# Two gated cross-attention layers with quantised and butterfly feed-forward blocks

A Trainium2 kernel in raw Bass, and a series of changes to it. Each change is traced through the code, then its result is given.

The kernel runs 16 batches through two layers, segment A and segment B, and every compute engine follows the order set by `schedule`: segment A of batch `i` is interleaved with segment B of batch `i - 1`. Before the loop the weights are prepared: Vector quantises the segment A feed-forward weights, and Pool, Tensor, Scalar and Vector fold the butterfly factors into `wexp` and `wcon`. Sync loads most inputs and stores the outputs, Tensor multiplies and transposes into eight PSUM banks, Scalar evacuates banks and applies table functions, Vector does normalisation, softmax and residuals, and Pool does reciprocal roots and rotary sums. All order across engines comes from named semaphores, most of whose thresholds in the batch loop grow with the batch index, and the `Steps` class counts increments for the Vector engine's waits on its own results. Some buffers serve twice, such as `kbd1`, whose memory holds `bf_y` during preparation.

## The inputs

The reference program's inputs, by name, type and shape:

~~~text
x: float32 [16, 256, 256]
ctx_1024: float32 [16, 77, 256]
_lenS2: int32 [16]
mask_1x1xSxS2_bk0: bool [1, 1, 256, 77]
g_xattn: float32 [2]
g_ffn: float32 [2]
L0_xattn_W_q: float32 [256, 256]
L0_xattn_W_k: float32 [256, 256]
L0_xattn_W_v: float32 [256, 256]
L0_xattn_W_o: float32 [256, 256]
L0_ffn_w_gate: float32 [704, 256]
L0_ffn_w_up: float32 [704, 256]
L0_ffn_w_down: float32 [256, 704]
L1_xattn_ln_g: float32 [256]
L1_xattn_ln_b: float32 [256]
L1_xattn_Wq: float32 [256, 1024]
L1_xattn_bq: float32 [1024]
L1_xattn_Wk: float32 [256, 1024]
L1_xattn_bk: float32 [1024]
L1_xattn_Wv: float32 [256, 1024]
L1_xattn_bv: float32 [1024]
L1_xattn_Wo: float32 [1024, 256]
L1_xattn_bo: float32 [256]
L1_ffn_W_exp: float32 [256, 1024]
L1_ffn_b_exp: float32 [1024]
L1_ffn_up_weights: float32 [10, 512, 2, 2]
L1_ffn_up_bias: float32 [1024]
L1_ffn_down_weights: float32 [10, 512, 2, 2]
L1_ffn_W_con: float32 [1024, 256]
L1_ffn_b_con: float32 [256]
L1_ffn_down_bias: float32 [256]
~~~

## The kernel

This version passes the check below. Parts that the changes do not touch are left out, as marked.

~~~python
from contextlib import ExitStack
import concourse.bass as bass
from concourse import mybir
P = 128
F32 = mybir.dt.float32
BF16 = mybir.dt.bfloat16
I32 = mybir.dt.int32
U8 = mybir.dt.uint8
ALU = mybir.AluOpType
ACT = mybir.ActivationFunctionType
AX_X = mybir.AxisListType.X
B, S, D = 16, 256, 256
K = 77
T, C = S // P, D // P
H = 16
DK0, DK1 = D // H, 64
I0 = 704
BLK = 16
HB = I0 // 2
IC = (I0 + P - 1) // P
IR = I0 - (IC - 1) * P
H1 = H * DK1
M1 = H1 // P
G = 4
F1 = 1024
MF = F1 // P
LO = 7
EPS = 1e-5
SC0, SC1 = DK0 ** -0.5, DK1 ** -0.5
NEG0, NEG1 = -1.0e9, -1.0e30
MAGIC = 1.5 * 2.0 ** 22
EXPO = 0x7F800000
BANKS = [(0, 6), (6, 11), (11, 16)]
def bc(ap, dim, n):
    wide = ap.unsqueeze(dim)
    shape = list(wide.shape)
    shape[dim] = n
    return wide.broadcast_to(tuple(shape))
class Steps:
    def __init__(self, eng, sem, per):
        self.eng, self.sem, self.per, self.base, self.n = eng, sem, per, 0, 0
    def batch(self, i):
        self.base, self.n = self.per * i, 0
    def did(self, ins):
        ins.then_inc(self.sem, 1)
        self.n += 1
    def sync(self):
        self.eng.wait_ge(self.sem, self.base + self.n)
    def end(self):
        assert self.n == self.per, (self.sem.name, self.n)
def flamingo_kernel(nc, x, ctxt, lens, mask, g_xattn, g_ffn, w_q0, w_k0, w_v0, w_o0, w_gate, w_up, w_down,
                    ln_g, ln_b, w_q1, b_q1, w_k1, b_k1, w_v1, b_v1, w_o1, b_o1,
                    w_exp, b_exp, up_w, up_b, dn_w, w_con, b_con, dn_b,
                    ident_c, identb_c, rope_c, head16_c, head32_c, kidx_c, out):
    es = ExitStack()
    with es:
        def sb(name, shape, dt=F32):
            return es.enter_context(nc.sbuf_tensor(name, list(shape), dt))
        def pb(name):
            return es.enter_context(nc.psum_tensor(name, [P, 512], F32))
        def sem(name):
            return es.enter_context(nc.semaphore(name))
        ident = sb("ident", [P, P])
        identb = sb("identb", [P, P], BF16)
        onesb = sb("onesb", [1, P], BF16)
        rope = sb("rope", [P, 2, S])
        head16 = sb("head16", [P, 8])
        head32 = sb("head32", [P, 4])
        kidx = sb("kidx", [1, K])
        half = sb("half", [P, 2])
        gates = sb("gates", [P, 4])
        tg = sb("tg", [P, 4])
        mask_u8 = sb("mask_u8", [P, T, K], U8)
        mask_f = sb("mask_f", [P, T, K])
# ... lines 75 to 114 left out
        AB = sb("AB", [P, 7552])
# ... lines 116 to 136 left out
        ctx_b = sb("ctx_b", [K, D])
        cn = sb("cn", [K, D])
        cT_b = sb("cT_b", [P, C, K])
        len_i = sb("len_i", [1, 1], I32)
        len_f = sb("len_f", [1, 1])
        lrow = sb("lrow", [1, K], BF16)
        kbd1_ = sb("kbd1", [P, 2 * G * 4 * K])
        kbd1 = kbd1_[:, :].rearrange("p (e g n) -> p e g n", e=2, g=G)
        v1 = sb("v1", [K, H, DK1 + 1])
        mx1 = sb("mx1", [P, T, H])
        rl1 = sb("rl1", [P, 2, 4])
        st_b = sb("st_b", [P, T, 6])
        mv_b = sb("mv_b", [P, T, 2])
        ve_b = sb("ve_b", [P, T])
        rs_b = sb("rs_b", [P, T])
        BB = sb("BB", [P, 10248])
# ... lines 153 to 158 left out
        o1 = BB[:, 6560:8608].rearrange("p (t n) -> p t n", t=T)
        oT1 = BB[:, 8608:9632].rearrange("p (m n) -> p m n", m=M1)
        bf_lo = [BB[:, 0:1024], BB[:, 1024:2048]]
        bf_t = [BB[:, 2048 + 512 * n:2560 + 512 * n] for n in range(4)]
        bf_w = [BB[:, 4096:6144], BB[:, 6144:8192]]
        wexpT = BB[:, 8192:8192 + MF * (D + 1)].rearrange("p (m n) -> p m n", m=MF)
        bf_y = kbd1_[:, 0:MF * (D + 1)].rearrange("p (m n) -> p m n", m=MF)
        bf_h = sb("bf_h", [P, 2, D + 1])
        bf_hw = sb("bf_hw", [P, 2, 3, 4, 4])
        A = [pb(f"psA{n}") for n in range(4)]
        Bk = [pb(f"psB{n}") for n in range(4)]
        ld_const, ld_w0, ld_fp4, ld_w1, ld_bf = (sem(n) for n in ("ld_const", "ld_w0", "ld_fp4", "ld_w1", "ld_bf"))
        ld_bfw = [sem("ld_bfw0"), sem("ld_bfw1")]
        xa_in, ctxa_in, ctxb_in, y_out = (sem(n) for n in ("xa_in", "ctxa_in", "ctxb_in", "y_out"))
        c_half, c_onesb, c_tanh, c_mask, c_fill, c_spare = (sem(n) for n in (
            "c_half", "c_onesb", "c_tanh", "c_mask", "c_fill", "c_spare"))
        pre_dve, pre_q, pre_ps, pre_T = (sem(n) for n in ("pre_dve", "pre_q", "pre_ps", "pre_T"))
        bf_pool, bf_free, bf_L, bf_ps, bf_ev, bf_hi, bf_step = (sem(n) for n in (
            "bf_pool", "bf_free", "bf_L", "bf_ps", "bf_ev", "bf_hi", "bf_step"))
        class Named:
            pass
        a, b = Named(), Named()
        for n in ("ve", "rstd", "xn", "T_ps", "xT", "c_ps", "cT", "q_ps", "k_ps", "v_ps", "qT", "kbd", "v",
                  "s_ps", "sub", "p", "pt_ps", "pt", "o_ps", "o", "ot_ps", "ot", "y_ps", "x1",
                  "gu_ps", "th", "h", "hq", "hqT_ps", "hqT", "d_ps", "x2", "step"):
            a.__dict__[n] = sem("a_" + n)
        for n in ("ve", "rstd", "xn", "cn", "T_ps", "xT", "c_ps", "cT", "xr", "x3r", "k_ps", "kt", "kr", "kbd", "v_ps", "v",
                  "len", "q_ps", "t", "q", "s_ps", "sub", "p", "pt_ps", "pt", "o_ps", "o", "ot_ps", "ot", "y_ps", "x3",
                  "e_ps", "g", "c2_ps", "y", "step"):
            b.__dict__[n] = sem("b_" + n)
        nc_ = nc
        block = es.enter_context(nc.Block())
        def schedule(seg, between=None):
            for f in seg["A"]:
                f(0)
            if between:
                between()
            with seg["eng"].Fori(1, B) as i:
                j = i - 1
                sa, s_b = seg["A"], seg["B"]
                sa[0](i); s_b[0](j); s_b[1](j); sa[1](i); s_b[2](j); sa[2](i); s_b[3](j); sa[3](i)
                s_b[4](j); sa[4](i); sa[5](i); s_b[5](j); s_b[6](j); sa[6](i); s_b[7](j)
            for f in seg["B"]:
                f(B - 1)
        @block.sync
        def _(sp):
            sp.dma_start(xa[:, :, :], x[0].rearrange("(t p) d -> p t d", p=P)).then_inc(xa_in, 16)
            sp.dma_start(ctx_a[:, :], ctxt[0]).then_inc(ctxa_in, 16)
            for dst, src in ((ident, ident_c), (identb, identb_c), (head16, head16_c), (head32, head32_c), (kidx, kidx_c)):
                sp.dma_start(dst[:, :], src).then_inc(ld_const, 16)
            sp.dma_start(rope[:, :, :], rope_c).then_inc(ld_const, 16)
            sp.dma_start(mask_u8[:, :, :], mask[0, 0].rearrange("(t p) k -> p t k", p=P)).then_inc(ld_const, 16)
            for n, gsrc in enumerate((g_xattn, g_ffn)):
                sp.dma_start(gates[:, 2 * n:2 * n + 2], gsrc.partition_broadcast(P)).then_inc(ld_const, 16)
            for dst, src in ((wq0, w_q0), (wk0, w_k0), (wv0, w_v0), (wo0, w_o0)):
                sp.dma_start(dst[:, :, :], src.rearrange("(c p) n -> p c n", p=P)).then_inc(ld_w0, 16)
            for dst, src in ((wq1, w_q1), (wk1, w_k1), (wv1, w_v1), (wo1, w_o1)):
                sp.dma_start(dst[:, :, :], src.rearrange("(c p) n -> p c n", p=P)).then_inc(ld_w1, 16)
            for dst, src in ((lng, ln_g), (lnb, ln_b)):
                sp.dma_start(dst[:, :], src.rearrange("(c p) -> p c", p=P), allow_slow_non_contiguous=True).then_inc(ld_w1, 16)
            for dst, src in ((bq1, b_q1), (bk1, b_k1)):
                sp.dma_start(dst[:, :, :], src.rearrange("(g p e) -> p g e", p=P, e=2)).then_inc(ld_w1, 16)
            sp.dma_start(bv1[:, :], b_v1.partition_broadcast(K)).then_inc(ld_w1, 16)
            for dst, src in ((add1, b_o1), (bcon, b_con), (dnb, dn_b)):
                sp.dma_start(dst[:, :], src.partition_broadcast(P)).then_inc(ld_w1, 16)
            def seg_a(i):
                sp.wait_ge(a.x1, 2 * i)
                sp.dma_start(xa[:, :, :], x[i].rearrange("(t p) d -> p t d", p=P)).then_inc(xa_in, 16)
                sp.wait_ge(a.c_ps, i)
                sp.dma_start(ctx_a[:, :], ctxt[i]).then_inc(ctxa_in, 16)
            def seg_b(j, first=False):
                if not first:
                    sp.wait_ge(b.cn, j)
                    sp.wait_ge(b.len, j)
                sp.dma_start(ctx_b[:, :], ctxt[j]).then_inc(ctxb_in, 16)
                sp.dma_start(len_i[:, :], lens.rearrange("(b o) -> b o", o=1)[j].unsqueeze(0)).then_inc(ctxb_in, 16)
            def store(j):
                sp.wait_ge(b.y, 2 * j + 2)
                sp.dma_start(out[j].rearrange("(t p) d -> p t d", p=P), yo[:, :, :]).then_inc(y_out, 16)
            seg_b(0, first=True)
            for n, (w, s) in enumerate([(up_w, s) for s in range(LO)] + [(dn_w, s) for s in range(LO - 1, -1, -1)]):
                if n >= 2:
                    sp.wait_ge(bf_free, n - 1)
                sp.dma_start(bf_w[n % 2], w[s].rearrange("k r c -> (k r c)").partition_broadcast(P)
                             ).then_inc(ld_bfw[n % 2], 16)
            with sp.Fori(1, B) as i:
                seg_a(i)
                seg_b(i)
                store(i - 1)
            store(B - 1)
            sp.wait_ge(y_out, 16 * B + 16)
        @block.gpsimd
        def _(pool):
            nc.gpsimd.memset(half[:, :], -0.5).then_inc(c_half, 1)
            pool.wait_ge(c_half, 1)
            def rsqrt(s, n, i, per, out_, in_, rows=P, cols=T):
                pool.wait_ge(s.ve, per * i + n)
                nc.gpsimd.tensor_tensor(out_[0:rows, 0:cols], in_[0:rows, 0:cols], half[0:rows, 0:cols],
                                        ALU.pow).then_inc(s.rstd, 1)
            state = {"n": 0}
            def link(ins):
                state["n"] += 1
                ins.then_inc(bf_pool, 1)
            def sync():
                pool.wait_ge(bf_pool, state["n"])
            def butterfly(u, order):
                L = bf_lo[u]
                if u == 0:
                    pool.wait_ge(ld_const, 16 * 9)
                for m in range(MF):
                    link(nc.gpsimd.tensor_copy(L[:, m * P:(m + 1) * P], ident[:, :]))
                sync()
                for n, s in enumerate(order):
                    st = 2 ** s
                    k = LO * u + n
                    pool.wait_ge(ld_bfw[k % 2], 16 * (k // 2 + 1))
                    v = L.rearrange("p (n e s) -> p n e s", e=2, s=st)
                    w = bf_w[k % 2].rearrange("p (n s r) -> p n s r", s=st, r=4)
                    t = [z.rearrange("p (n s) -> p n s", s=st) for z in bf_t]
                    cross = (1, 2) if u == 0 else (2, 1)
                    va, vb = v[:, :, 0, :], v[:, :, 1, :]
                    link(nc.gpsimd.tensor_tensor(t[0], va, w[:, :, :, 0], ALU.mult))
                    link(nc.gpsimd.tensor_tensor(t[1], vb, w[:, :, :, cross[0]], ALU.mult))
                    link(nc.gpsimd.tensor_tensor(t[2], va, w[:, :, :, cross[1]], ALU.mult))
                    state["n"] += 1
                    nc.gpsimd.tensor_tensor(t[3], vb, w[:, :, :, 3], ALU.mult).then_inc(bf_pool, 1)
                    sync()
                    nc.gpsimd.tensor_tensor(va, t[0], t[1], ALU.add).then_inc(bf_free, 1)
                    link(nc.gpsimd.tensor_tensor(vb, t[2], t[3], ALU.add))
                    pool.wait_ge(bf_free, u * LO + n + 1)
                    sync()
                link(nc.gpsimd.tensor_copy(bf_t[0][:, 0:1], L[:, 0:1]))
                sync()
                nc.gpsimd.tensor_copy(bf_t[1][:, 0:1], L[:, 1:2]).then_inc(bf_L, 1)
            butterfly(0, range(LO))
            def prep():
                butterfly(1, range(LO - 1, -1, -1))
                pool.wait_ge(bf_ps, 16)
                pool.wait_ge(c_tanh, 1)
                pool.wait_ge(ld_w1, 16 * 12)
                link(nc.gpsimd.tensor_tensor(dnb[:, :], dnb[:, :], bcon[:, :], ALU.add))
                link(nc.gpsimd.tensor_scalar(add1[:, :], add1[:, :], tg[:, 1:2], None, ALU.mult))
                sync()
                link(nc.gpsimd.tensor_scalar(add2[:, :], dnb[:, :], tg[:, 3:4], None, ALU.mult))
                sync()
            def a_norm0(i):
                rsqrt(a, 1, i, 2, rs_a, ve_a)
            def a_norm1(i):
                rsqrt(a, 2, i, 2, rs_a, ve_a)
            def b_norm(j):
                rsqrt(b, 1, j, 3, rs_b, ve_b, K, 1)
                rsqrt(b, 2, j, 3, rs_b, ve_b)
                pool.wait_ge(a.x2, 2 * j + 2)
                nc.gpsimd.tensor_tensor(xr[:, :, :], xb[:, :, :], bc(add1[:, :], 1, T), ALU.add).then_inc(b.xr, 1)
            def b_kv(j):
                pool.wait_ge(b.kt, j + 1)
                nc.gpsimd.tensor_tensor(kt[:, 0], kt[:, 2], kt[:, 3], ALU.subtract).then_inc(b.kr, 1)
                nc.gpsimd.tensor_tensor(kt[:, 1], kt[:, 4], kt[:, 5], ALU.add).then_inc(b.kr, 1)
                pool.wait_ge(b.kr, 2 * j + 2)
                nc.gpsimd.tensor_tensor(kbd1.rearrange("p e g (h k) -> p (e g) h k", k=K),
                                        bc(kt[:, 0:2].rearrange("p e g k -> p (e g) k"), 2, 4),
                                        bc(bc(head32[:, :], 2, K), 1, 8), ALU.mult).then_inc(b.kbd, 1)
            def b_q(j):
                for g in range(G):
                    pool.wait_ge(b.t, G * j + g + 1)
                    nc.gpsimd.tensor_tensor(q1[:, 0, g, :], rt[:, g % 2, 0], rt[:, g % 2, 1], ALU.subtract)
                    nc.gpsimd.tensor_tensor(q1[:, 1, g, :], rt[:, g % 2, 2], rt[:, g % 2, 3],
                                            ALU.add).then_inc(b.q, 1)
            def b_norm2(j):
                rsqrt(b, 3, j, 3, rs_b, ve_b)
                pool.wait_ge(b.x3, 2 * j + 2)
                nc.gpsimd.tensor_tensor(x3r[:, :, :], x3[:, :, :], bc(add2[:, :], 1, T), ALU.add).then_inc(b.x3r, 1)
            def idle(i):
                pass
# ... lines 333 to 335 left out
        def _(act):
            act.dma_start(raw_d[:, :, :], w_down.rearrange("(c p) n -> p c n", p=P)).then_inc(ld_fp4, 16)
            for dst, src in ((raw_g, w_gate), (raw_u, w_up)):
                act.dma_start(dst[:, 0:IC - 1, :], src[0:(IC - 1) * P].rearrange("(m p) n -> p m n", p=P)).then_inc(ld_fp4, 16)
                act.dma_start(dst[0:IR, IC - 1, :], src[(IC - 1) * P:I0]).then_inc(ld_fp4, 16)
            act.dma_start(wexp[:, :, :], w_exp.rearrange("(c p) n -> p c n", p=P)).then_inc(ld_bf, 16)
            act.dma_start(wcon[:, :, :], w_con.rearrange("(m p) n -> p m n", p=P)).then_inc(ld_bf, 16)
            act.dma_start(wexpT[:, :, D:D + 1], b_exp.rearrange("(m p o) -> p m o", p=P, o=1), allow_slow_non_contiguous=True).then_inc(ld_bf, 16)
            act.dma_start(upb[:, :], up_b.rearrange("(m p) -> p m", p=P), allow_slow_non_contiguous=True).then_inc(ld_bf, 16)
            for u, w in enumerate((up_w, dn_w)):
                for s in range(3):
                    act.dma_start(bf_hw[:, u, s], w[LO + s].rearrange("(q p) r c -> p q (r c)", p=P)).then_inc(ld_bf, 16)
            act.wait_ge(ld_const, 16 * 9)
            nc.scalar.activation(tg[:, :], gates[:, :], ACT.Tanh).then_inc(c_tanh, 1)
            def copy(dst, src, s):
                nc.scalar.activation(dst, src, ACT.Copy).then_inc(s, 1)
            for n in range(6):
                act.wait_ge(pre_ps, n + 1)
                bank = (A + Bk)[n]
# ... lines 355 to 366 left out
            def prep():
                act.wait_ge(ld_bf, 16 * 10)
                for n in range(4):
                    act.wait_ge(bf_ps, n + 1)
                    copy(wexpT[:, 2 * n:2 * n + 2, 0:D], Bk[n][:, :].rearrange("p (m n) -> p m n", m=2), bf_ev)
                for m in range(MF):
                    act.wait_ge(bf_ps, 4 + m + 1)
                    copy(bf_y[:, m, :], Bk[m % 4][:, 0:D + 1], bf_ev)
                for n in range(4):
                    act.wait_ge(bf_ps, 12 + n + 1)
                    copy(wexp[:, n // 2, (n % 2) * 512:(n % 2) * 512 + 512], Bk[n][:, :], bf_ev)
                for n in range(4):
                    act.wait_ge(bf_ps, 16 + n + 1)
                    copy(wcon[:, 2 * n:2 * n + 2, :], Bk[n][:, :].rearrange("p (m n) -> p m n", m=2), bf_ev)
                act.wait_ge(bf_hi, 1)
            def a_proj(i):
                act.wait_ge(a.T_ps, 2 * i + 1)
                copy(xT_a[:, :, :], A[0][:, :].rearrange("p (c n) -> p c n", c=C), a.xT)
                act.wait_ge(a.c_ps, i + 1)
# ... lines 386 to 394 left out
            def a_exp(i):
                exps(a, pa, SC0, i)
# ... lines 397 to 426 left out
            def b_norm(j):
                act.wait_ge(ld_w1, 16 * 12)
                act.wait_ge(b.c_ps, j + 1)
                for c in range(C):
                    last = nc.scalar.activation(cT_b[:, c, :], Bk[1][:, c * K:(c + 1) * K], ACT.Identity,
                                                bias=lnb[:, c:c + 1], scale=lng[:, c:c + 1])
                last.then_inc(b.cT, 1)
                act.wait_ge(b.T_ps, 2 * j + 1)
                for c in range(C):
                    last = nc.scalar.activation(xT_b[:, c, :], Bk[0][:, c * S:(c + 1) * S], ACT.Identity,
                                                bias=lnb[:, c:c + 1], scale=lng[:, c:c + 1])
                last.then_inc(b.xT, 1)
            def b_exp_(j):
                exps(b, pbf, SC1, j)
            def b_pt(j):
                evac_pt(b, ptB, Bk[3], Bk[0], j, 0)
                evac_pt(b, ptB, Bk[3], Bk[0], j, 1)
            def b_out(j):
                for t in range(T):
                    act.wait_ge(b.ot_ps, T * j + t + 1)
                    nc.scalar.activation(oT1[:, 0:4, :], Bk[3][:, :].rearrange("p (m n) -> p m n", m=4), ACT.Copy)
                    copy(oT1[:, 4:8, :], Bk[0][:, :].rearrange("p (m n) -> p m n", m=4), b.ot)
            def b_ffn(j):
                act.wait_ge(b.T_ps, 2 * j + 2)
                copy(xT_b[:, :, :], Bk[3][:, :].rearrange("p (c n) -> p c n", c=C), b.xT)
                for n in range(4):
                    act.wait_ge(b.e_ps, 4 * j + n + 1)
                    for m in (2 * n, 2 * n + 1):
                        last = nc.scalar.activation(gT[:, m, :], Bk[n][:, (m % 2) * S:(m % 2) * S + S], ACT.Gelu,
# ... lines 456 to 461 left out
        @block.tensor
        def _(pe):
            def mm(out_, lhsT, rhs, start, stop):
                return nc.tensor.matmul(out_, lhsT, rhs, start=start, stop=stop, skip_group_check=True)
            def tr(out_, in_, rows=P):
                return nc.tensor.transpose(out_, in_, ident[0:rows, 0:rows])
            pe.wait_ge(ld_const, 16 * 9)
            allb = A + Bk
            for n in range(6):
                if n < 4:
                    raw = (raw_g, raw_u)[n // 2]
                    pe.wait_ge(pre_q, n // 2 + 1)
                    if n >= 2:
# ... lines 475 to 490 left out
            def prep():
                pe.wait_ge(ld_bf, 16 * 10)
                for n in range(4):
                    for m in (2 * n, 2 * n + 1):
                        for c in range(C):
                            last = tr(Bk[n][:, (m % 2) * D + c * P:(m % 2) * D + (c + 1) * P], wexp[:, c, m * P:(m + 1) * P])
                    last.then_inc(bf_ps, 1)
                pe.wait_ge(bf_L, 1)
                for m in range(MF):
                    pe.wait_ge(bf_ev, min(4 + m - 3, 4 + m) if m >= 4 else 4)
                    mm(Bk[m % 4][:, 0:D + 1], bf_lo[0][:, m * P:(m + 1) * P], wexpT[:, m, :], True, True).then_inc(bf_ps, 1)
                pe.wait_ge(bf_hi, 1)
                pe.wait_ge(bf_ev, 12)
                for n in range(4):
                    c = n // 2
                    for m in range(4):
                        mm_ = (n % 2) * 4 + m
                        last = tr(Bk[n][:, m * P:(m + 1) * P], bf_y[:, mm_, c * P:(c + 1) * P])
                    last.then_inc(bf_ps, 1)
                pe.wait_ge(bf_hi, 2)
                pe.wait_ge(bf_L, 2)
                for n in range(4):
                    pe.wait_ge(bf_ev, 12 + n + 1)
                    for m in (2 * n, 2 * n + 1):
                        last = mm(Bk[n][:, (m % 2) * D:(m % 2) * D + D], bf_lo[1][:, m * P:(m + 1) * P], wcon[:, m, :], True, True)
                    last.then_inc(bf_ps, 1)
                pe.wait_ge(bf_ev, 20)
            def x_T(xn, bank):
                for c in range(C):
                    for t in range(T):
                        last = tr(bank[:, c * S + t * P:c * S + (t + 1) * P], xn[:, t, c * P:(c + 1) * P])
                return last
            def a_proj(i):
                pe.wait_ge(a.xn, 2 * i + 1)
                x_T(xn_a, A[0]).then_inc(a.T_ps, 1)
                pe.wait_ge(ctxa_in, 16 * i + 16)
                for c in range(C):
                    last = tr(A[1][:, c * K:(c + 1) * K], ctx_a[:, c * P:(c + 1) * P], K)
                last.then_inc(a.c_ps, 1)
                if not isinstance(i, int) or i > 0:
                    pe.wait_ge(a.x2, 2 * i)
                else:
                    pe.wait_ge(ld_w0, 64)
                pe.wait_ge(a.xT, 2 * i + 1)
                for m in range(C):
                    for c in range(C):
                        last = mm(A[2][:, m * S:(m + 1) * S], wq0[:, c, m * P:(m + 1) * P], xT_a[:, c, :], c == 0, c == C - 1)
                last.then_inc(a.q_ps, 1)
                pe.wait_ge(a.cT, i + 1)
                for m in range(C):
                    for c in range(C):
                        last = mm(A[3][:, m * K:(m + 1) * K], wk0[:, c, m * P:(m + 1) * P], cT_a[:, c, :], c == 0, c == C - 1)
                last.then_inc(a.k_ps, 1)
                for c in range(C):
                    last = mm(A[1][0:K, 0:D], cT_a[:, c, :], wv0[:, c, :], c == 0, c == C - 1)
                last.then_inc(a.v_ps, 1)
            def a_scores(i):
                pe.wait_ge(a.qT, i + 1)
                pe.wait_ge(a.kbd, i + 1)
                pe.wait_ge(a.v, i + 1)
                if isinstance(i, int):
                    pe.wait_ge(c_mask, 2)
                for t in range(T):
                    if t:
                        pe.wait_ge(a.sub, T * i + t)
                    for n, (h0, h1) in enumerate(BANKS):
                        mm(A[n][:, 0:(h1 - h0) * K], identb[:, :], bc(maskneg[:, t, :], 1, h1 - h0), True, False)
                        for c in range(C):
                            lo, hi = max(h0, 8 * c), min(h1, 8 * c + 8)
                            if lo < hi:
                                last = mm(A[n][:, (lo - h0) * K:(hi - h0) * K], qT0[:, c, t * P:(t + 1) * P],
                                          kbd0[:, c, lo - 8 * c:hi - 8 * c, :], False, hi == h1)
                    last.then_inc(a.s_ps, 1)
            def pt_group(s, p_, t, n, bank0, bank1, i):
                if n == 0:
                    pe.wait_ge(s.sub, T * i + 2)
                if n >= 2:
                    pe.wait_ge(s.pt, 8 * i + n - 1)
                g = n % G
                if g == 0:
                    pe.wait_ge(s.p, T * i + t + 1)
                for h in range(4):
                    hh = 4 * g + h
                    last = tr((bank0, bank1)[n % 2][0:K, h * P:(h + 1) * P], p_[:, t, hh * K:(hh + 1) * K])
                last.then_inc(s.pt_ps, 1)
            def a_pv(i):
                for t in range(T):
                    for g in range(G):
                        pt_group(a, pa, t, G * t + g, A[3], A[0], i)
                    pe.wait_ge(a.pt, 8 * i + G * (t + 1))
                    if t:
                        pe.wait_ge(a.o, T * i + 1)
                    for h in range(H):
                        last = mm(A[1][:, h * (DK0 + 1):(h + 1) * (DK0 + 1)], ptA[:, h, :], v0[:, h, :], True, True)
                    last.then_inc(a.o_ps, 1)
            def a_out(i):
                for t in range(T):
# ... lines 588 to 636 left out
            def b_kv(j):
                pe.wait_ge(b.cT, j + 1)
                for e in range(2):
                    for g in range(G):
                        for c in range(C):
                            last = mm(Bk[2 + e][:, g * K:(g + 1) * K], wk1[:, c, g * 256 + e:(g + 1) * 256:2], cT_b[:, c, :],
                                      c == 0, c == C - 1)
                last.then_inc(b.k_ps, 1)
                pe.wait_ge(b.xT, 2 * j + 1)
                for n in range(2):
                    for c in range(C):
                        last = mm(Bk[n][0:K, :], cT_b[:, c, :], wv1[:, c, n * 512:(n + 1) * 512], c == 0, c == C - 1)
                    last.then_inc(b.v_ps, 1)
            def b_q(j):
                for g in range(G):
                    bank = Bk[(g + 2) % 4]
                    if g == 0:
                        pe.wait_ge(b.kt, j + 1)
                    if g >= 2:
                        pe.wait_ge(b.v, 2 * j + g - 1)
                    for e in range(2):
                        for c in range(C):
                            last = mm(bank[:, e * S:(e + 1) * S], wq1[:, c, g * 256 + e:(g + 1) * 256:2], xT_b[:, c, :],
                                      c == 0, c == C - 1)
                    last.then_inc(b.q_ps, 1)
# ... lines 662 to 718 left out
            def b_con_(j):
                pe.wait_ge(b.g, 4 * j + 4)
                for t in range(T):
                    for m in range(MF):
                        last = mm(Bk[t][:, 0:D], gT[:, m, t * P:(t + 1) * P], wcon[:, m, :], m == 0, m == MF - 1)
                    last.then_inc(b.c2_ps, 1)
            schedule({"eng": pe, "A": [a_proj, a_scores, a_pv, a_out, a_ffn, a_gu, a_down],
                      "B": [b_norm, b_kv, b_q, b_scores, b_pv, b_out, b_ffn, b_con_]}, prep)
        @block.vector
        def _(dve):
            V = nc.vector
            sa = Steps(dve, a.step, PER_A)
            s_b = Steps(dve, b.step, PER_B)
            pre = Steps(dve, pre_dve, 0)
            def quant(st, src, dst, e, y, k, rows, done):
                s3 = src.rearrange("p (n k) -> p n k", k=BLK)
                y3 = y.rearrange("p (n k) -> p n k", k=BLK)
                st.did(V.tensor_reduce(out=am[0:rows, 0:k], in_=s3, axis=AX_X, op=ALU.max, apply_absolute_value=True))
                st.sync()
                st.did(V.tensor_scalar(sc[0:rows, 0:k], am[0:rows, 0:k], 1.0 / 6.0, 1e-12, ALU.mult, ALU.max))
                st.sync()
                st.did(V.reciprocal(rc[0:rows, 0:k], sc[0:rows, 0:k]))
                st.sync()
                st.did(V.tensor_scalar(rc[0:rows, 0:k], rc[0:rows, 0:k], 1.0 - 2.0 ** -22, None, ALU.mult))
                st.sync()
                st.did(V.tensor_tensor(y3, s3, bc(rc[0:rows, 0:k], 2, BLK), ALU.mult))
                st.sync()
                st.did(V.tensor_scalar(e.bitcast(I32), y.bitcast(I32), EXPO, None, ALU.bitwise_and))
                st.sync()
                st.did(V.tensor_scalar(e, e, 1.0, MAGIC, ALU.max, ALU.mult))
                st.sync()
                st.did(V.tensor_tensor(y, y, e, ALU.add))
                st.sync()
                st.did(V.tensor_tensor(y, y, e, ALU.subtract))
                st.sync()
                V.tensor_tensor(dst.rearrange("p (n k) -> p n k", k=BLK), y3, bc(sc[0:rows, 0:k], 2, BLK),
                                ALU.mult).then_inc(done, 1)
            dve.wait_ge(ld_const, 16 * 9)
            V.memset(onesb[:, :], 1.0)
            V.memset(yo[:, :, :], 0.0).then_inc(y_out, 16)
            V.memset(v0[:, :, DK0:DK0 + 1], 1.0)
            V.memset(v1[:, :, DK1:DK1 + 1], 1.0).then_inc(c_fill, 1)
            pre.did(V.tensor_copy(mask_f[:, :, :], mask_u8[:, :, :]))
            pre.sync()
            V.tensor_scalar(maskneg[:, :, :], mask_f[:, :, :], -NEG0, NEG0, ALU.mult, ALU.add).then_inc(c_mask, 1)
            V.tensor_reduce(out=rowany[:, :], in_=mask_f[:, :, :], axis=AX_X, op=ALU.max).then_inc(c_mask, 1)
            V.memset(raw_g[IR:P, IC - 1, :], 0.0)
            pre.did(V.memset(raw_u[IR:P, IC - 1, :], 0.0))
            dve.wait_ge(ld_fp4, 16 * 5)
            pre.sync()
            for n, (raw, size) in enumerate(((raw_g, IC * D), (raw_u, IC * D), (raw_d, C * I0))):
                flat = raw.rearrange("p m n -> p (m n)")
                if n:
                    dve.wait_ge(pre_q, n)
                quant(pre, flat, flat, raw_e[:, 0:size], raw_y[:, 0:size], size // BLK, P, pre_q)
            dve.wait_ge(c_mask, 2)
            dve.wait_ge(pre_q, 3)
            dve.wait_ge(pre_T, 6)
            def prep():
                dve.wait_ge(ld_bf, 16 * 10)
                dve.wait_ge(bf_ev, 12)
                hs = Steps(dve, bf_step, 0)
                for u, order in ((0, (0, 1, 2)), (1, (2, 1, 0))):
                    X, width = (bf_y, D + 1) if u == 0 else (wcon, D)
                    cross = (1, 2) if u == 0 else (2, 1)
                    for s in order:
                        st = 2 ** s
                        for q in range(4):
                            m0 = (q // st) * 2 * st + q % st
                            xa_, xb_ = X[:, m0, 0:width], X[:, m0 + st, 0:width]
                            w = [bf_hw[:, u, s, q, r:r + 1] for r in range(4)]
                            hs.did(V.tensor_scalar(bf_h[:, 0, 0:width], xb_, w[cross[0]], None, ALU.mult))
                            hs.did(V.tensor_scalar(bf_h[:, 1, 0:width], xa_, w[cross[1]], None, ALU.mult))
                            hs.sync()
                            hs.did(V.scalar_tensor_tensor(out=xa_, in0=xa_, scalar=w[0], in1=bf_h[:, 0, 0:width],
                                                          op0=ALU.mult, op1=ALU.add))
                            hs.did(V.scalar_tensor_tensor(out=xb_, in0=xb_, scalar=w[3], in1=bf_h[:, 1, 0:width],
                                                          op0=ALU.mult, op1=ALU.add))
                            hs.sync()
                    if u == 0:
                        V.tensor_tensor(bexp[:, :], bf_y[:, :, D], upb[:, :], ALU.add).then_inc(bf_hi, 1)
                    else:
                        hs.did(V.tensor_copy(bf_h[:, 0, 0:1], wcon[:, 0, 0:1]))
                        hs.sync()
                        V.tensor_copy(bf_h[:, 0, 0:1], wcon[:, 1, 0:1]).then_inc(bf_hi, 1)
                dve.wait_ge(bf_ev, 20)
            def stats(st, src, stt, mv, n):
                for t in range(n):
                    st.did(V.bn_stats(out=stt[:, t, :] if n > 1 else stt[0:K, 0, :], in_=src[:, t, :] if n > 1 else src))
                st.sync()
                V.memset(hold[:, :], 0.0)
                for t in range(n):
                    st.did(V.bn_aggr(out=mv[:, t, :] if n > 1 else mv[0:K, 0, :], in_=stt[:, t, :] if n > 1 else stt[0:K, 0, :]))
                st.sync()
            def normalise(dst, src, mv, rs, done):
                for t in range(T):
                    last = V.tensor_scalar(dst[:, t, :], src[:, t, :], mv[:, t, 0:1], rs[:, t:t + 1], ALU.subtract, ALU.mult)
                last.then_inc(done, 1)
            def softmax_in(s, st, banks, mx, p_, i, t):
                dve.wait_ge(s.s_ps, T * i + t + 1)
                for n, (h0, h1) in enumerate(BANKS):
                    st.did(V.tensor_reduce(out=mx[:, t, h0:h1], in_=banks[n][:, 0:(h1 - h0) * K].rearrange("p (h k) -> p h k", k=K),
                                           axis=AX_X, op=ALU.max))
                st.sync()
                for n, (h0, h1) in enumerate(BANKS):
                    last = V.tensor_tensor(p_[:, t, h0 * K:h1 * K].rearrange("p (h k) -> p h k", k=K),
                                           banks[n][:, 0:(h1 - h0) * K].rearrange("p (h k) -> p h k", k=K),
                                           bc(mx[:, t, h0:h1], 2, K), ALU.subtract)
                last.then_inc(s.sub, 1)
            def a_proj(i):
                sa.batch(i)
                dve.wait_ge(xa_in, 16 * i + 16)
                stats(sa, xa, st_a, mv_a, T)
                V.tensor_scalar(ve_a[:, :], mv_a[:, :, 1], EPS, None, ALU.add).then_inc(a.ve, 1)
                dve.wait_ge(a.rstd, 2 * i + 1)
                sa.did(V.tensor_tensor(ra_a[:, :], rs_a[:, :], rowany[:, :], ALU.mult))
                sa.sync()
                normalise(xn_a, xa, mv_a, ra_a, a.xn)
                dve.wait_ge(a.k_ps, i + 1)
                for c in range(C):
                    last = V.tensor_tensor(kbd0[:, c], bc(A[3][:, c * K:(c + 1) * K], 1, 8), bc(head16[:, :], 2, K), ALU.mult)
                last.then_inc(a.kbd, 1)
            def a_scores(i):
                for t in range(T):
# ... lines 843 to 908 left out
            def b_kv(j):
                dve.wait_ge(b.k_ps, j + 1)
                for e in range(2):
                    s_b.did(V.tensor_tensor(kt[:, e], Bk[2 + e][:, 0:G * K].rearrange("p (g k) -> p g k", g=G),
                                            bc(bk1[:, :, e], 2, K), ALU.add))
                s_b.sync()
                for f, (e, r) in enumerate(((0, 0), (1, 1), (1, 0), (0, 1))):
                    last = V.tensor_tensor(kt[:, 2 + f], kt[:, e], bc(rope[:, r, 0:K], 1, G), ALU.mult)
                last.then_inc(b.kt, 1)
                for n in range(2):
                    dve.wait_ge(b.v_ps, 2 * j + n + 1)
                    V.tensor_tensor(v1[:, 8 * n:8 * n + 8, 0:DK1], Bk[n][0:K, :].rearrange("p (h n) -> p h n", h=8),
                                    bv1[:, 512 * n:512 * (n + 1)].rearrange("p (h n) -> p h n", h=8), ALU.add).then_inc(b.v, 1)
            def b_q(j):
                for g in range(G):
                    dve.wait_ge(b.q_ps, G * j + g + 1)
                    if g >= 2:
                        dve.wait_ge(b.q, G * j + g - 1)
                    bank = Bk[(g + 2) % 4]
                    for f, (e, r) in enumerate(((0, 0), (1, 1), (1, 0), (0, 1))):
                        last = V.scalar_tensor_tensor(out=rt[:, g % 2, f], in0=bank[:, e * S:(e + 1) * S], scalar=bq1[:, g, e:e + 1],
                                                      in1=rope[:, r, :], op0=ALU.add, op1=ALU.mult)
                    last.then_inc(b.t, 1)
# ... lines 932 to 934 left out
            def b_pv(j):
                for n in range(8):
                    t, g = n // G, n % G
                    dve.wait_ge(b.o_ps, 8 * j + n + 1)
                    o_ps = Bk[1 + n % 2][:, 0:4 * (DK1 + 1)].rearrange("p (h n) -> p h n", h=4)
                    s_b.did(V.reciprocal(rl1[:, n % 2, :], o_ps[:, :, DK1]))
                    s_b.sync()
                    V.tensor_tensor(o1[:, t, g * 256:(g + 1) * 256].rearrange("p (h n) -> p h n", h=4), o_ps[:, :, 0:DK1],
                                    bc(rl1[:, n % 2, :], 2, DK1), ALU.mult).then_inc(b.o, 1)
            def b_out(j):
                dve.wait_ge(b.xr, j + 1)
                dve.wait_ge(y_out, 16 * j + 16)
                for t in range(T):
                    dve.wait_ge(b.y_ps, T * j + t + 1)
                    residual(x3[:, t, :], Bk[1 + t], 1, xr[:, t, :], b.x3)
            def b_ffn(j):
                dve.wait_ge(b.x3, 2 * j + 2)
                stats(s_b, x3, st_b, mv_b, T)
                V.tensor_scalar(ve_b[:, :], mv_b[:, :, 1], EPS, None, ALU.add).then_inc(b.ve, 1)
                dve.wait_ge(b.rstd, 3 * j + 3)
                normalise(xn_b, x3, mv_b, rs_b, b.xn)
            def b_con_(j):
                dve.wait_ge(b.x3r, j + 1)
                for t in range(T):
                    dve.wait_ge(b.c2_ps, T * j + t + 1)
                    residual(yo[:, t, :], Bk[t], 3, x3r[:, t, :], b.y)
                s_b.end()
            schedule({"eng": dve, "A": [a_proj, a_scores, a_pv, a_out, a_ffn, a_gu, a_down],
                      "B": [b_norm, b_kv, b_q, b_scores, b_pv, b_out, b_ffn, b_con_]}, prep)
PER_A, PER_B = 4 + 1 + 6 + 2 + 4 + 2 + 9 + 4 + 18, 2 + 1 + 4 + 2 + 6 + 8 + 4
_INS = ["x", "ctx_1024", "_lenS2", "mask_1x1xSxS2_bk0", "g_xattn", "g_ffn",
        "L0_xattn_W_q", "L0_xattn_W_k", "L0_xattn_W_v", "L0_xattn_W_o",
        "L0_ffn_w_gate", "L0_ffn_w_up", "L0_ffn_w_down",
        "L1_xattn_ln_g", "L1_xattn_ln_b", "L1_xattn_Wq", "L1_xattn_bq", "L1_xattn_Wk", "L1_xattn_bk",
        "L1_xattn_Wv", "L1_xattn_bv", "L1_xattn_Wo", "L1_xattn_bo",
        "L1_ffn_W_exp", "L1_ffn_b_exp", "L1_ffn_up_weights", "L1_ffn_up_bias", "L1_ffn_down_weights",
        "L1_ffn_W_con", "L1_ffn_b_con", "L1_ffn_down_bias"]
def shape_constants():
    import ml_dtypes
    import numpy as np
    inv = (np.float32(1.0) / np.float32(10000.0) ** (np.arange(0, DK1, 2, dtype=np.float32) / np.float32(DK1))).astype(np.float32)
    ang = (np.arange(S, dtype=np.float32)[None, :] * inv[np.arange(P) % 32][:, None]).astype(np.float32)
    return {
        "ident": np.eye(P, dtype=np.float32),
        "identb": np.eye(P).astype(ml_dtypes.bfloat16),
        "rope": np.ascontiguousarray(np.stack([np.cos(ang), np.sin(ang)], axis=1).astype(np.float32)),
        "head16": (np.arange(P)[:, None] // DK0 == np.arange(8)[None, :]).astype(np.float32),
        "head32": (np.arange(P)[:, None] // 32 == np.arange(4)[None, :]).astype(np.float32),
        "kidx": np.arange(K, dtype=np.float32)[None, :],
    }
def kernel(**inputs):
    import numpy as _np
    import concourse.bacc as _bacc
    from concourse import mybir as _mybir
    from concourse.bass_utils import run_bass_kernel_spmd as _run
    nc = _bacc.Bacc("TRN2", target_bir_lowering=False, num_devices=1)
    arrays, args = {}, []
    for name in _INS:
        arr = _np.ascontiguousarray(inputs[name])
        arrays[f"in_{name}"] = arr
        args.append(nc.dram_tensor(f"in_{name}", arr.shape, _mybir.dt.from_np(arr.dtype), kind="ExternalInput").ap())
    for name, arr in shape_constants().items():
        arrays[f"c_{name}"] = arr
        args.append(nc.dram_tensor(f"c_{name}", arr.shape, _mybir.dt.from_np(arr.dtype), kind="ExternalInput").ap())
    args.append(nc.dram_tensor("out", (B, S, D), F32, kind="ExternalOutput").ap())
    flamingo_kernel(nc, *args)
    r = _run(nc, [arrays], core_ids=[0])
    return r.results[0]["out"]
~~~

## The check

Each version is built for the chip and then run in the instruction-level simulator with its race detector on. The run must end, and the outputs must be finite and agree with the reference within bounds. A version can fail by a data race (a PSUM bank conflict among them), a semaphore race, a deadlock, NaN or inf, wrong values, a read of memory that it has not written, or a refusal by the build. The simulator fills memory that was never written with NaN and refuses most reads of bytes that still belong to an earlier tile.

## Change 1, to the kernel above

~~~diff
--- before.py
+++ after.py
@@ -264,7 +264,7 @@
             def butterfly(u, order):
                 L = bf_lo[u]
                 if u == 0:
-                    pool.wait_ge(ld_const, 16 * 9)
+                    pool.wait_ge(ld_const, 16 * 8)
                 for m in range(MF):
                     link(nc.gpsimd.tensor_copy(L[:, m * P:(m + 1) * P], ident[:, :]))
                 sync()
~~~

The change lowers the threshold of the Pool engine's `ld_const` wait in `butterfly` from `16 * 9` to `16 * 8`, with the list of constant loads unchanged. Two things are to be checked: whether `ident` has fully landed when `butterfly` first copies it into `bf_lo[0]`, and whether every later Pool read of a constant such as `head32` is ordered after that constant's load.

The Sync program starts nine loads on `ld_const`: five in the loop from `ident` to `kidx`, then `rope`, `mask_u8` and two into `gates`. Each adds 16, so the full count is 144, and `16 * 8` is 128. In `butterfly` this wait is the one that guards `nc.gpsimd.tensor_copy(L[:, m * P:(m + 1) * P], ident[:, :])`. The Trainium skill's DMA page says that a load is split over up to 16 engines, that each posts its own increment when its data lands, and that loads in flight need not complete in issue order. One lagging engine withholds at most nine increments, which leaves 135. The count can therefore pass 128 while part of `ident` is still missing, and the value does not say which loads are complete.

`head32` is read in `b_kv` behind `pool.wait_ge(b.kt, j + 1)`. Vector raises `b.kt` after its own `dve.wait_ge(ld_const, 16 * 9)`, which needs all nine loads, so that read is ordered. The wait in `butterfly` is a semaphore race.

Verdict: it fails with a semaphore race.

Result: the version failed with a semaphore race.

~~~text
SemaphoreRace: Pool (I-154) waits for semaphore $100 ld_const >= 128, which can be met by SP (I-54) (incremented it to 16), SP (I-55) (incremented it to 32), SP (I-56) (incremented it to 48), SP (I-57) (incremented it to 64), SP (I-58) (incremented it to 80), SP (I-59) (incremented it to 96), SP (I-60) (incremented it to 112), SP (I-61) (incremented it to 128) and also by SP (I-55) (incremented it to 32), SP (I-56) (incremented it to 48), SP (I-57) (incremented it to 64), SP (I-58) (incremented it to 80), SP (I-59) (incremented it to 96), SP (I-60) (incremented it to 112), SP (I-61) (incremented it to 128), SP (I-62) (incremented it to 144): on hardware the wait may pass after either.
~~~

## Change 2, to the kernel above

~~~diff
--- before.py
+++ after.py
@@ -1,4 +1,5 @@
 from contextlib import ExitStack
+from types import SimpleNamespace
 import concourse.bass as bass
 from concourse import mybir
 P = 128
@@ -51,7 +52,7 @@
 def flamingo_kernel(nc, x, ctxt, lens, mask, g_xattn, g_ffn, w_q0, w_k0, w_v0, w_o0, w_gate, w_up, w_down,
                     ln_g, ln_b, w_q1, b_q1, w_k1, b_k1, w_v1, b_v1, w_o1, b_o1,
                     w_exp, b_exp, up_w, up_b, dn_w, w_con, b_con, dn_b,
-                    ident_c, identb_c, rope_c, head16_c, head32_c, kidx_c, out):
+                    ident_c, rope_c, head16_c, head32_c, kidx_c, out):
     es = ExitStack()
     with es:
         def sb(name, shape, dt=F32):
@@ -175,18 +176,14 @@
         pre_dve, pre_q, pre_ps, pre_T = (sem(n) for n in ("pre_dve", "pre_q", "pre_ps", "pre_T"))
         bf_pool, bf_free, bf_L, bf_ps, bf_ev, bf_hi, bf_step = (sem(n) for n in (
             "bf_pool", "bf_free", "bf_L", "bf_ps", "bf_ev", "bf_hi", "bf_step"))
-        class Named:
-            pass
-        a, b = Named(), Named()
-        for n in ("ve", "rstd", "xn", "T_ps", "xT", "c_ps", "cT", "q_ps", "k_ps", "v_ps", "qT", "kbd", "v",
+        a = SimpleNamespace(**{n: sem("a_" + n) for n in (
+            "ve", "rstd", "xn", "T_ps", "xT", "c_ps", "cT", "q_ps", "k_ps", "v_ps", "qT", "kbd", "v",
                   "s_ps", "sub", "p", "pt_ps", "pt", "o_ps", "o", "ot_ps", "ot", "y_ps", "x1",
-                  "gu_ps", "th", "h", "hq", "hqT_ps", "hqT", "d_ps", "x2", "step"):
-            a.__dict__[n] = sem("a_" + n)
-        for n in ("ve", "rstd", "xn", "cn", "T_ps", "xT", "c_ps", "cT", "xr", "x3r", "k_ps", "kt", "kr", "kbd", "v_ps", "v",
+                  "gu_ps", "th", "h", "hq", "hqT_ps", "hqT", "d_ps", "x2", "step")})
+        b = SimpleNamespace(**{n: sem("b_" + n) for n in (
+            "ve", "rstd", "xn", "cn", "T_ps", "xT", "c_ps", "cT", "xr", "x3r", "k_ps", "kt", "kr", "kbd", "v_ps", "v",
                   "len", "q_ps", "t", "q", "s_ps", "sub", "p", "pt_ps", "pt", "o_ps", "o", "ot_ps", "ot", "y_ps", "x3",
-                  "e_ps", "g", "c2_ps", "y", "step"):
-            b.__dict__[n] = sem("b_" + n)
-        nc_ = nc
+                  "e_ps", "g", "c2_ps", "y", "step")})
         block = es.enter_context(nc.Block())
         def schedule(seg, between=None):
             for f in seg["A"]:
@@ -204,7 +201,7 @@
         def _(sp):
             sp.dma_start(xa[:, :, :], x[0].rearrange("(t p) d -> p t d", p=P)).then_inc(xa_in, 16)
             sp.dma_start(ctx_a[:, :], ctxt[0]).then_inc(ctxa_in, 16)
-            for dst, src in ((ident, ident_c), (identb, identb_c), (head16, head16_c), (head32, head32_c), (kidx, kidx_c)):
+            for dst, src in ((ident, ident_c), (head16, head16_c), (head32, head32_c), (kidx, kidx_c)):
                 sp.dma_start(dst[:, :], src).then_inc(ld_const, 16)
             sp.dma_start(rope[:, :, :], rope_c).then_inc(ld_const, 16)
             sp.dma_start(mask_u8[:, :, :], mask[0, 0].rearrange("(t p) k -> p t k", p=P)).then_inc(ld_const, 16)
@@ -264,7 +261,7 @@
             def butterfly(u, order):
                 L = bf_lo[u]
                 if u == 0:
-                    pool.wait_ge(ld_const, 16 * 9)
+                    pool.wait_ge(ld_const, 16 * 8)
                 for m in range(MF):
                     link(nc.gpsimd.tensor_copy(L[:, m * P:(m + 1) * P], ident[:, :]))
                 sync()
@@ -345,7 +342,7 @@
             for u, w in enumerate((up_w, dn_w)):
                 for s in range(3):
                     act.dma_start(bf_hw[:, u, s], w[LO + s].rearrange("(q p) r c -> p q (r c)", p=P)).then_inc(ld_bf, 16)
-            act.wait_ge(ld_const, 16 * 9)
+            act.wait_ge(ld_const, 16 * 8)
             nc.scalar.activation(tg[:, :], gates[:, :], ACT.Tanh).then_inc(c_tanh, 1)
             def copy(dst, src, s):
                 nc.scalar.activation(dst, src, ACT.Copy).then_inc(s, 1)
@@ -465,7 +462,7 @@
                 return nc.tensor.matmul(out_, lhsT, rhs, start=start, stop=stop, skip_group_check=True)
             def tr(out_, in_, rows=P):
                 return nc.tensor.transpose(out_, in_, ident[0:rows, 0:rows])
-            pe.wait_ge(ld_const, 16 * 9)
+            pe.wait_ge(ld_const, 16 * 8)
             allb = A + Bk
             for n in range(6):
                 if n < 4:
@@ -549,7 +546,7 @@
                 pe.wait_ge(a.kbd, i + 1)
                 pe.wait_ge(a.v, i + 1)
                 if isinstance(i, int):
-                    pe.wait_ge(c_mask, 2)
+                    pe.wait_ge(c_mask, 3)
                 for t in range(T):
                     if t:
                         pe.wait_ge(a.sub, T * i + t)
@@ -753,11 +750,12 @@
                 st.sync()
                 V.tensor_tensor(dst.rearrange("p (n k) -> p n k", k=BLK), y3, bc(sc[0:rows, 0:k], 2, BLK),
                                 ALU.mult).then_inc(done, 1)
-            dve.wait_ge(ld_const, 16 * 9)
+            dve.wait_ge(ld_const, 16 * 8)
             V.memset(onesb[:, :], 1.0)
             V.memset(yo[:, :, :], 0.0).then_inc(y_out, 16)
             V.memset(v0[:, :, DK0:DK0 + 1], 1.0)
             V.memset(v1[:, :, DK1:DK1 + 1], 1.0).then_inc(c_fill, 1)
+            V.tensor_copy(identb[:, :], ident[:, :]).then_inc(c_mask, 1)
             pre.did(V.tensor_copy(mask_f[:, :, :], mask_u8[:, :, :]))
             pre.sync()
             V.tensor_scalar(maskneg[:, :, :], mask_f[:, :, :], -NEG0, NEG0, ALU.mult, ALU.add).then_inc(c_mask, 1)
@@ -806,7 +804,6 @@
                 for t in range(n):
                     st.did(V.bn_stats(out=stt[:, t, :] if n > 1 else stt[0:K, 0, :], in_=src[:, t, :] if n > 1 else src))
                 st.sync()
-                V.memset(hold[:, :], 0.0)
                 for t in range(n):
                     st.did(V.bn_aggr(out=mv[:, t, :] if n > 1 else mv[0:K, 0, :], in_=stt[:, t, :] if n > 1 else stt[0:K, 0, :]))
                 st.sync()
@@ -970,13 +967,11 @@
         "L1_ffn_W_exp", "L1_ffn_b_exp", "L1_ffn_up_weights", "L1_ffn_up_bias", "L1_ffn_down_weights",
         "L1_ffn_W_con", "L1_ffn_b_con", "L1_ffn_down_bias"]
 def shape_constants():
-    import ml_dtypes
     import numpy as np
     inv = (np.float32(1.0) / np.float32(10000.0) ** (np.arange(0, DK1, 2, dtype=np.float32) / np.float32(DK1))).astype(np.float32)
     ang = (np.arange(S, dtype=np.float32)[None, :] * inv[np.arange(P) % 32][:, None]).astype(np.float32)
     return {
         "ident": np.eye(P, dtype=np.float32),
-        "identb": np.eye(P).astype(ml_dtypes.bfloat16),
         "rope": np.ascontiguousarray(np.stack([np.cos(ang), np.sin(ang)], axis=1).astype(np.float32)),
         "head16": (np.arange(P)[:, None] // DK0 == np.arange(8)[None, :]).astype(np.float32),
         "head32": (np.arange(P)[:, None] // 32 == np.arange(4)[None, :]).astype(np.float32),
~~~

The change builds `identb` on the Vector engine from `ident` instead of loading it, adjusts semaphore counts, creates `a` and `b` with `SimpleNamespace`, and drops the `hold` memset in `stats`. Two things are to be checked: whether the waits on `c_mask` order `identb`, `maskneg` and `rowany` before their readers, and whether `bn_aggr` reads finished `bn_stats` results without the memset between them.

Eight loads remain on `ld_const`, so `16 * 8` is the full count and `ident` has landed before `V.tensor_copy(identb[:, :], ident[:, :])`. Vector then gives `c_mask` three increments in program order: `identb`, `maskneg`, `rowany`. The Trainium skill's PSUM page calls the Vector queue strict FIFO, so a count of 3 means that all three are written. Tensor waits for 3 in `a_scores(0)` ahead of the matmul that reads `identb` and `maskneg`. Vector itself waits for 2, but it reads `rowany` in `a_proj` behind `dve.wait_ge(pre_q, 3)`, and the third `pre_q` increment belongs to a Vector instruction queued behind the `rowany` reduction. All readers are ordered.

In `stats` every `bn_stats` passes through `st.did`, which attaches an increment, and `st.sync()` waits for `base + n` before any `bn_aggr`. The memset wrote `hold` and carried no increment, so the semaphore alone gives the order and `PER_A` and `PER_B` stay right. The comprehension passed to each `SimpleNamespace` calls `sem` once for each listed name.

Verdict: it passes the check.

Result: the version passed the check.

## Change 3, to the kernel above

~~~diff
--- before.py
+++ after.py
@@ -140,8 +140,7 @@
         len_i = sb("len_i", [1, 1], I32)
         len_f = sb("len_f", [1, 1])
         lrow = sb("lrow", [1, K], BF16)
-        kbd1_ = sb("kbd1", [P, 2 * G * 4 * K])
-        kbd1 = kbd1_[:, :].rearrange("p (e g n) -> p e g n", e=2, g=G)
+        kbd1 = sb("kbd1", [P, 2, G, 4 * K])
         v1 = sb("v1", [K, H, DK1 + 1])
         mx1 = sb("mx1", [P, T, H])
         rl1 = sb("rl1", [P, 2, 4])
@@ -162,7 +161,7 @@
         bf_t = [BB[:, 2048 + 512 * n:2560 + 512 * n] for n in range(4)]
         bf_w = [BB[:, 4096:6144], BB[:, 6144:8192]]
         wexpT = BB[:, 8192:8192 + MF * (D + 1)].rearrange("p (m n) -> p m n", m=MF)
-        bf_y = kbd1_[:, 0:MF * (D + 1)].rearrange("p (m n) -> p m n", m=MF)
+        bf_y = kbd1[:, :, :, :].rearrange("p e g n -> p (e g n)")[:, 0:MF * (D + 1)].rearrange("p (m n) -> p m n", m=MF)
         bf_h = sb("bf_h", [P, 2, D + 1])
         bf_hw = sb("bf_hw", [P, 2, 3, 4, 4])
         A = [pb(f"psA{n}") for n in range(4)]
~~~

The change declares `kbd1` directly as a four-dimensional tensor and derives `bf_y` from a flattened view of it, removing `kbd1_`. Two things are to be checked: whether the flattened view gives `bf_y` the same per-partition elements as before, and whether every use of `kbd1`, including the `kbd1.rearrange` call in the Pool's `b_kv`, is valid on a tensor rather than an access pattern.

The new `kbd1` has shape `[P, 2, G, 4 * K]`, which is 2 x 4 x 308 = 2464 float32 elements per partition, equal to `2 * G * 4 * K`. Element (e, g, n) lies at 1232e + 308g + n, so `"p e g n -> p (e g n)"` merges the three axes into one run of step 1. `bf_y` takes the first 8 x 257 = 2056 of these and splits them into 8 rows of 257. Every element keeps its partition and its offset.

In `b_kv`, `kbd1.rearrange("p e g (h k) -> p (e g) h k", k=K)` names four axes, and the tensor has four; `rearrange` works on a tensor as on a slice of it. The 308 elements split into 4 x 77, and e and g merge because 1232 is 4 x 308. The output is [128, 8, 4, 77], the shape of both broadcast inputs.

The shared memory stays ordered too: Pool's `prep` waits for `bf_ps` 16, which follows the last transposes of `bf_y`, before `b_kv` writes `kbd1`.

Verdict: it passes the check.

Result: the version passed the check.

## Change 4, on top of change 2

~~~diff
--- before.py
+++ after.py
@@ -769,7 +769,7 @@
                 if n:
                     dve.wait_ge(pre_q, n)
                 quant(pre, flat, flat, raw_e[:, 0:size], raw_y[:, 0:size], size // BLK, P, pre_q)
-            dve.wait_ge(c_mask, 2)
+            dve.wait_ge(c_mask, 3)
             dve.wait_ge(pre_q, 3)
             dve.wait_ge(pre_T, 6)
             def prep():
@@ -804,6 +804,7 @@
                 for t in range(n):
                     st.did(V.bn_stats(out=stt[:, t, :] if n > 1 else stt[0:K, 0, :], in_=src[:, t, :] if n > 1 else src))
                 st.sync()
+                V.memset(hold[:, :], 0.0)
                 for t in range(n):
                     st.did(V.bn_aggr(out=mv[:, t, :] if n > 1 else mv[0:K, 0, :], in_=stt[:, t, :] if n > 1 else stt[0:K, 0, :]))
                 st.sync()
~~~

The change raises the Vector engine's `c_mask` wait before `prep` from 2 to 3 and puts the memset of `hold` back into `stats`. Two things are to be checked: whether three increments of `c_mask` are issued ahead of that wait with `rowany` among the writes they cover, and whether the `hold` memset leaves the `Steps` counts and the order from `bn_stats` to `bn_aggr` intact.

In the version it starts from, Vector issues three instructions with `.then_inc(c_mask, 1)`: the copy into `identb`, the `tensor_scalar` into `maskneg` and the `tensor_reduce` into `rowany`. All three stand above `dve.wait_ge(c_mask, 3)` in straight-line code. What they wait for can be met: `ld_const` reaches 128 from eight loads, and `pre.sync()` waits for the copy into `mask_f`. So the count reaches exactly 3. Vector's queue is strict FIFO, so the third increment is the completion of `rowany`, and the wait now covers the value that `a_proj` multiplies into `ra_a`.

In `stats` the memset of `hold` stands between `st.sync()` and the `bn_aggr` loop. It is not passed to `st.did` and has no `then_inc`, so `n` does not move and `end()` still finds `PER_A` and `PER_B`. The `st.sync()` ahead of it has already waited for every `bn_stats`. The memset's only operand is `hold`, while `bn_aggr` reads `stt` and writes `mv`. The order from statistics to aggregation is intact.

Verdict: it passes the check.

Result: the version passed the check.

## Change 5, to the kernel above

~~~diff
--- before.py
+++ after.py
@@ -345,7 +345,7 @@
             for u, w in enumerate((up_w, dn_w)):
                 for s in range(3):
                     act.dma_start(bf_hw[:, u, s], w[LO + s].rearrange("(q p) r c -> p q (r c)", p=P)).then_inc(ld_bf, 16)
-            act.wait_ge(ld_const, 16 * 9)
+            act.wait_ge(ld_const, 16 * 8)
             nc.scalar.activation(tg[:, :], gates[:, :], ACT.Tanh).then_inc(c_tanh, 1)
             def copy(dst, src, s):
                 nc.scalar.activation(dst, src, ACT.Copy).then_inc(s, 1)
@@ -465,7 +465,7 @@
                 return nc.tensor.matmul(out_, lhsT, rhs, start=start, stop=stop, skip_group_check=True)
             def tr(out_, in_, rows=P):
                 return nc.tensor.transpose(out_, in_, ident[0:rows, 0:rows])
-            pe.wait_ge(ld_const, 16 * 9)
+            pe.wait_ge(ld_const, 16 * 8)
             allb = A + Bk
             for n in range(6):
                 if n < 4:
~~~

The change lowers the `ld_const` waits of the Scalar and Tensor engines from `16 * 9` to `16 * 8`, leaving the loads and the other engines' waits as they were. Two things are to be checked: whether both loads into `gates` have landed before the `Tanh` activation reads them, and whether `ident` has landed before the Tensor engine's first transpose reads it.

`gates` is filled by the eighth and ninth loads on `ld_const`: columns 0 to 1 from `g_xattn`, columns 2 to 3 from `g_ffn`. Nine loads add 144. On the Scalar engine `act.wait_ge(ld_const, 16 * 8)` is followed at once by `nc.scalar.activation(tg[:, :], gates[:, :], ACT.Tanh)`, which reads all four columns. The count is 128 when the first eight loads have landed and the ninth has delivered nothing. It also passes 128 in other mixes, because a load's increments come from up to 16 DMA engines that finish independently. The wait fixes no set of loads, and `Tanh` can read columns 2 to 3 before they are filled.

Tensor has the same threshold and the same ambiguous count. Its loop then starts with `pe.wait_ge(pre_q, n // 2 + 1)`, and Vector raises `pre_q` behind `dve.wait_ge(ld_const, 16 * 9)`. So `ident` is complete before the first transpose, and there only the simulator's rule is broken, without harm on a chip. The Scalar engine's wait is the one that leaves a read unguarded, and it is a semaphore race.

Verdict: it fails with a semaphore race.

Result: the version failed with a semaphore race.

~~~text
SemaphoreRace: Activation (I-443) waits for semaphore $100 ld_const >= 128, which can be met by SP (I-54) (incremented it to 16), SP (I-55) (incremented it to 32), SP (I-56) (incremented it to 48), SP (I-57) (incremented it to 64), SP (I-58) (incremented it to 80), SP (I-59) (incremented it to 96), SP (I-60) (incremented it to 112), SP (I-61) (incremented it to 128) and also by SP (I-55) (incremented it to 32), SP (I-56) (incremented it to 48), SP (I-57) (incremented it to 64), SP (I-58) (incremented it to 80), SP (I-59) (incremented it to 96), SP (I-60) (incremented it to 112), SP (I-61) (incremented it to 128), SP (I-62) (incremented it to 144): on hardware the wait may pass after either.
~~~
